# A change to a kernel

A Trainium2 kernel in Tile for eight cores. Each change is traced through the code before it is run; then its result is given, and at the end why.

## The inputs

From the reference program:

~~~python
kernel_name = 'mk_xattn_seq_d1_seqx_r4_64a91f'
~~~

The reference program's inputs, by name, type and shape, before any split over the cores:

~~~text
x: bfloat16 [16, 112, 320]
ctx_2048: bfloat16 [16, 375, 512]
fside_S_0: bfloat16 [112]
L0_xattn_W_q: bfloat16 [320, 320]
L0_xattn_W_k: bfloat16 [512, 320]
L0_xattn_W_v: bfloat16 [512, 320]
L0_xattn_W_k_ip: bfloat16 [512, 320]
L0_xattn_W_v_ip: bfloat16 [512, 320]
L0_xattn_W_out: bfloat16 [320, 320]
L0_xattn_b_out: bfloat16 [320]
~~~

## The kernel

This version passes the check below.

~~~python
from contextlib import ExitStack
from concourse import mybir
from concourse.libnrt import (
    PhysicalAddress,
    get_dma_mask_from_physical,
    logical_to_physical_core_id,
)
F32 = mybir.dt.float32
BF = mybir.dt.bfloat16
ACT = mybir.ActivationFunctionType
ALU = mybir.AluOpType
AX = mybir.AxisListType
ET = mybir.EngineType
S, C, E, H, DH, T, NIP = 112, 320, 512, 20, 16, 371, 4
TB = 124
NT = (124, 124, 123)
VW_ = 21
CH = 4
CW = CH * S
CS = (128, 128, 64)
LSC = 2.0 ** 20
GROUPS = [list(range(8))]
def input_shard_spec():
    b8 = ("core_a", "core_b", "hbm")
    return {"x": (b8, None, None), "ctx_2048": (b8, None, None)}
def kernel(tc, ins, outs):
    nc = tc.nc
    x, ctx, fside = ins["x"], ins["ctx_2048"], ins["fside_S_0"]
    W = {k: ins["L0_xattn_" + k] for k in ("W_q", "W_k", "W_v", "W_k_ip", "W_v_ip", "W_out", "b_out")}
    out = outs[0]
    PE, V, A, G, SP = nc.tensor, nc.vector, nc.scalar, nc.gpsimd, nc.sync
    with ExitStack() as st:
        sb = st.enter_context(tc.sbuf_pool(name="sb", bufs=1))
        ps_s = st.enter_context(tc.psum_pool(name="ps_s", bufs=2))
        ps_q = st.enter_context(tc.psum_pool(name="ps_q", bufs=1))
        ps_y = st.enter_context(tc.psum_pool(name="ps_y", bufs=2))
        ps_m = st.enter_context(tc.psum_pool(name="ps_m", bufs=2))
        ps_r = st.enter_context(tc.psum_pool(name="ps_r", bufs=1))
        def t(shape, dt, name):
            return sb.tile(shape, dt, name=name)
        def bank(kind, shape, dt=F32):
            return {"s": ps_s, "y": ps_y, "m": ps_m, "r": ps_r, "q": ps_q}[kind].tile(shape, dt, name=kind)
        cx = [t([TB, 3, E], BF, f"cx{b}") for b in range(2)]
        ip_sb = t([8, E], BF, "ip_sb")
        wk = t([128, 4, C], BF, "wk")
        wv = t([128, 4, C + 8], BF, "wv")
        wki = t([128, 4, C], BF, "wki")
        wvi = t([128, 4, C], BF, "wvi")
        wq = t([80, 4, C], BF, "wq")
        wo = t([128, 3, C], BF, "wo")
        x_sb = t([S, 2, C], BF, "x_sb")
        bb = t([1, C], BF, "bb")
        fs_b = t([S, 1], BF, "fs_b")
        fs = t([S, 1], F32, "fs")
        wz = t([128, 512], BF, "wz")
        ident = t([128, 128], BF, "ident")
        m8 = t([128, 8], F32, "m8")
        sel = t([128, CH, CH], BF, "sel")
        onr = t([1, S], BF, "onr")
        NPT = 3
        PT = [t([TB, 3, CW + 16], BF, f"PT{i}") for i in range(NPT)]
        PR = [t([TB, 3, CW + 16], BF, f"PR{i}") for i in range(NPT)]
        kT = [t([128, 3, 3 * TB], BF, f"kT{b}") for b in range(2)]
        qb = [t([128, 3, 8, S], BF, f"qb{b}") for b in range(2)]
        va = [t([TB, 3, H, VW_], BF, f"va{b}") for b in range(2)]
        gat = [t([S, 7, C], BF, f"gat{b}") for b in range(2)]
        cT = [t([128, 4, 3 * TB], BF, f"cT{b}") for b in range(2)]
        U = [[t([TB, 3 * TB], BF, f"U{b}{i}") for i in range(3)] for b in range(2)]
        xT = t([80, 4, 2 * S], BF, "xT")
        qT = t([128, 3, 2 * S], BF, "qT")
        ipn = t([8, E], BF, "ipn")
        sq = t([8, E], F32, "sq")
        n2 = t([8, 1], F32, "n2")
        ipT = t([128, 4, 8], BF, "ipT")
        bdk = t([128, 3, 2, 8, 4], BF, "bdk")
        bdv = t([128, 3, 2, 8, 4], BF, "bdv")
        aip = t([S, 2, 80], F32, "aip")
        VWt = [t([80, C], BF, f"VW{b}") for b in range(2)]
        osb = [t([S, C], BF, f"osb{b}") for b in range(2)]
        oview = out.rearrange("(r b) s c -> b s r c", b=2)
        def w512(w):
            return w[:, :].rearrange("(k p) c -> p k c", p=128)
        R, Q = {}, {}
        held = {}
        def setup():
            cv = [ctx[b, 0:372, :].rearrange("(p j) e -> p j e", j=3) for b in range(2)]
            A.preload_act_table_set("natural_log_exp_and_others")
            SP.dma_start(out=cx[0][:, 0, :], in_=cv[0][:, 0, :])
            SP.dma_start(out=cx[0][:, 1:3, :], in_=cv[0][:, 1:3, :])
            SP.dma_start(out=x_sb[:, 0, :], in_=x[0, :, :])
            SP.dma_start(out=wq[:], in_=W["W_q"][:, :].rearrange("(k p) c -> p k c", p=80))
            for b in range(2):
                SP.dma_start(out=ip_sb[4 * b:4 * b + 4, :], in_=ctx[b, 371:375, :])
            SP.dma_start(out=wk[:], in_=w512(W["W_k"]))
            SP.dma_start(out=x_sb[:, 1, :], in_=x[1, :, :])
            SP.dma_start(out=wv[:, :, 0:C], in_=w512(W["W_v"]))
            SP.dma_start(out=cx[1][:], in_=cv[1])
            SP.dma_start(out=wki[:], in_=w512(W["W_k_ip"]))
            SP.dma_start(out=wvi[:], in_=w512(W["W_v_ip"]))
            SP.dma_start(out=wo[:, 0:2, :], in_=W["W_out"][0:256, :].rearrange("(k p) c -> p k c", p=128))
            SP.dma_start(out=wo[0:64, 2, :], in_=W["W_out"][256:320, :])
            V.memset(wz[:], 0.0)
            pz = bank("y", [128, 512])
            for _ in range(4):
                PE.matmul(pz[:], lhsT=wz[:, 0:128], rhs=wz[:], start=True, stop=True)
            G.memset(ident[:], 1.0)
            G.affine_select(out=ident[:], in_=ident[:], pattern=[[-1, 128]], compare_op=ALU.is_equal,
                            fill=0.0, base=0, channel_multiplier=1)
            G.memset(m8[:], DH ** -0.5)
            G.affine_select(out=m8[:], in_=m8[:], pattern=[[-16, 8]], compare_op=ALU.is_ge,
                            fill=0.0, base=0, channel_multiplier=1)
            G.affine_select(out=m8[:], in_=m8[:], pattern=[[16, 8]], compare_op=ALU.is_ge,
                            fill=0.0, base=15, channel_multiplier=-1)
            G.dma_start(out=fs_b[:], in_=fside[:].unsqueeze(1))
            G.dma_start(out=bb[:], in_=W["b_out"][:].unsqueeze(0))
            for i in range(NPT):
                G.memset(PT[i][:, :, CW:CW + 16], 0.0)
                G.memset(PR[i][:, :, CW:CW + 16], 0.0)
            for b in range(2):
                G.memset(va[b][:, :, :, 16:17], 1.0)
                G.memset(kT[b][64:128, 2, :], 0.0)
                G.memset(qb[b][64:128, 2, :, :].bitcast(F32), 0.0)
            G.memset(sel[:], 0.0)
            G.memset(sel[:].rearrange("p a b -> p (a b)")[:, 0:CH * CH:CH + 1], 1.0)
            G.memset(onr[:], 1.0)
            G.memset(gat[0][:].bitcast(F32), 0.0)
            G.memset(gat[1][:].bitcast(F32), 0.0)
            held["cc"] = st.enter_context(tc.collective(replica_groups=GROUPS, shared_outs=[g[:] for g in gat], sems=2))
            G.tensor_copy(out=fs[:], in_=fs_b[:])
        def ctr_half(b, pc, half, js=(0, 1, 2)):
            for j in js:
                for k in (2 * half, 2 * half + 1):
                    PE.transpose(pc[half][:, k % 2, j * TB:(j + 1) * TB], cx[b][:, j, 128 * k:128 * (k + 1)], ident[0:TB, 0:TB])
        def cev(b, pc, half, eng):
            (V.tensor_copy if eng is V else A.copy)(out=cT[b][:, 2 * half:2 * half + 2, :], in_=pc[half][:])
        def xtrans(b, kind="m"):
            bs = slice(b * S, (b + 1) * S)
            px = bank(kind, [80, 4, S], BF)
            for k in range(4):
                PE.transpose(px[:, k, :], x_sb[:, b, 80 * k:80 * k + 80], ident[0:S, 0:S])
            V.tensor_copy(out=xT[:, :, bs], in_=px[:])
        def qproj(b, kind="m"):
            bs = slice(b * S, (b + 1) * S)
            pq = bank(kind, [128, 3, S])
            for i in range(3):
                for k in range(4):
                    PE.matmul(pq[0:CS[i], i, :], lhsT=wq[:, k, 128 * i:128 * i + CS[i]], rhs=xT[:, k, bs],
                              start=k == 0, stop=k == 3)
            A.copy(out=qT[:, 0:2, bs], in_=pq[:, 0:2, :])
            A.copy(out=qT[0:64, 2, bs], in_=pq[0:64, 2, :])
        def qblk(b, i, eng, h0=0, h1=8):
            bs = slice(b * S, (b + 1) * S)
            n = CS[i]
            h1 = min(h1, n // 16)
            eng.tensor_tensor(out=qb[b][0:n, i, h0:h1, :], in0=qT[0:n, i, bs].unsqueeze(1).broadcast_to([n, h1 - h0, S]),
                              in1=m8[0:n, h0:h1].unsqueeze(2).broadcast_to([n, h1 - h0, S]), op=ALU.mult)
        def kproj(b, i, kind="m"):
            pk = bank(kind, [128, 3 * TB])
            for k in range(4):
                PE.matmul(pk[0:CS[i]], lhsT=wk[:, k, 128 * i:128 * i + CS[i]], rhs=cT[b][:, k, :], start=k == 0, stop=k == 3)
            A.copy(out=kT[b][0:CS[i], i, :], in_=pk[0:CS[i]])
        def gram(b, i, kind="m"):
            pg = held["pg", b, i] = bank(kind, [TB, 3 * TB])
            for k in range(4):
                PE.matmul(pg[:, i * TB:], lhsT=cT[b][:, k, i * TB:(i + 1) * TB], rhs=cT[b][:, k, i * TB:], start=k == 0, stop=k == 3)
        def gevac(b, i):
            pg = held["pg", b, i]
            V.tensor_copy(out=U[b][i][:, i * TB:(i + 1) * TB], in_=pg[:, i * TB:(i + 1) * TB])
            if i < 2:
                A.mul(out=U[b][i][:, (i + 1) * TB:], in_=pg[:, (i + 1) * TB:], mul=2.0)
        def gram_(b, i):
            gram(b, i)
            gevac(b, i)
        def vproj(b, j, kind="m"):
            pv = bank(kind, [TB, C + 8])
            for k in range(4):
                PE.matmul(pv[:], lhsT=cT[b][:, k, j * TB:(j + 1) * TB], rhs=wv[:, k, :], start=k == 0, stop=k == 3)
            A.copy(out=va[b][:, j, :, 0:16], in_=pv[:, 0:C].rearrange("p (h d) -> p h d", d=16))
            V.tensor_copy(out=va[b][:, j, :, 17:21], in_=pv[:, C + 4 * b:C + 4 * b + 4].unsqueeze(1).broadcast_to([TB, H, 4]))
        def ip_sq():
            A.activation(out=sq[:], in_=ip_sb[:], func=ACT.Square, accum_out=n2[:])
        def ip_ln():
            V.tensor_scalar(out=n2[:], in0=n2[:], scalar1=1e-24, scalar2=None, op0=ALU.max)
            A.activation(out=n2[:], in_=n2[:], func=ACT.Ln, scale=LSC)
            A.activation(out=n2[:], in_=n2[:], func=ACT.Exp, scale=-0.5)
        def ip_nrm():
            V.tensor_scalar(out=ipn[:], in0=ip_sb[:], scalar1=n2[:], scalar2=0.5 * LSC, op0=ALU.mult, op1=ALU.mult)
        def ip_trans(kind="m"):
            pt = bank(kind, [128, 8, 8], BF)
            for k in range(4):
                PE.transpose(pt[:, k, :], ip_sb[:, 128 * k:128 * (k + 1)], ident[0:8, 0:8])
                PE.transpose(pt[:, 4 + k, :], ipn[:, 128 * k:128 * (k + 1)], ident[0:8, 0:8])
            V.tensor_copy(out=wv[:, :, C:C + 8], in_=pt[:, 4:8, :])
            V.tensor_copy(out=ipT[:], in_=pt[:, 0:4, :])
        def ip_kv(wt, bd, kind="m"):
            pk = bank(kind, [128, 3, 2, 4])
            for i in range(3):
                for k in range(4):
                    PE.matmul(pk[0:CS[i], i], lhsT=wt[:, k, 128 * i:128 * i + CS[i]], rhs=ipT[:, k, :], start=k == 0, stop=k == 3)
            for i in range(3):
                n, nh = CS[i], CS[i] // 16
                V.tensor_tensor(out=bd[0:n, i, :, 0:nh, :], in0=pk[0:n, i].unsqueeze(2).broadcast_to([n, 2, nh, 4]),
                                in1=m8[0:n, 0:nh].unsqueeze(1).unsqueeze(3).broadcast_to([n, 2, nh, 4]), op=ALU.mult)
        def ip_score(b, kind="m"):
            pa = bank(kind, [S, 80])
            for i in range(3):
                n, nh = CS[i], CS[i] // 16
                PE.matmul(pa[:, 32 * i:32 * i + 4 * nh], lhsT=qT[0:n, i, b * S:(b + 1) * S], rhs=bdk[0:n, i, b, 0:nh, :], start=True, stop=True)
            V.tensor_copy(out=aip[:, b, :], in_=pa[:])
        def ip_vw(b, kind="m"):
            pw = bank(kind, [80, C])
            for i in range(3):
                n, nh = CS[i], CS[i] // 16
                PE.matmul(pw[32 * i:32 * i + 4 * nh, :], lhsT=bdv[0:n, i, b, 0:nh, :], rhs=wo[0:n, i, :], start=True, stop=True)
            A.mul(out=VWt[b][:], in_=pw[:], mul=DH ** 0.5)
        def score(b, c, nb, j):
            i, half = c // 2, c % 2
            s_ = bank("s", [128, 512])
            PE.matmul(s_[0:NT[j], 0:CW], lhsT=kT[b][:, i, j * TB:j * TB + NT[j]],
                      rhs=qb[b][:, i, 4 * half:4 * half + 4, :], start=True, stop=True)
            A.activation(out=PT[nb][0:NT[j], j, 0:CW], in_=s_[0:NT[j], 0:CW], func=ACT.Exp)
        def ymul(b, nb, j):
            P_, Q_ = PT[nb], PR[nb]
            y_ = bank("y", [128, 512])
            for i2 in range(j + 1):
                PE.matmul(y_[0:NT[j], 0:CW], lhsT=U[b][i2][0:NT[i2], j * TB:j * TB + NT[j]],
                          rhs=P_[0:NT[i2], i2, 0:CW], start=i2 == 0, stop=i2 == j)
            V.tensor_tensor(out=Q_[0:NT[j], j, 0:CW], in0=y_[0:NT[j], 0:CW], in1=P_[0:NT[j], j, 0:CW], op=ALU.mult)
        def pv_(b, c, nb):
            for hh in range(CH):
                h = CH * c + hh
                for j in range(3):
                    PE.matmul(R[b][:, h * VW_:(h + 1) * VW_], lhsT=PT[nb][0:NT[j], j, hh * S:hh * S + 128],
                              rhs=va[b][0:NT[j], j, h, :], start=j == 0, stop=j == 2)
        def presum(nb):
            Q_ = PR[nb]
            G.tensor_tensor(out=Q_[:, 0, 0:CW], in0=Q_[:, 0, 0:CW], in1=Q_[:, 1, 0:CW], op=ALU.add)
            G.tensor_tensor(out=Q_[0:NT[2], 0, 0:CW], in0=Q_[0:NT[2], 0, 0:CW], in1=Q_[0:NT[2], 2, 0:CW], op=ALU.add)
        def nsq(b, c, nb, js, first=True, last=True):
            for j in js:
                for hh in range(CH):
                    PE.matmul(Q["q"][:, b, CH * c:CH * c + CH], lhsT=PR[nb][0:NT[j], j, hh * S:hh * S + 128], rhs=sel[0:NT[j], hh, :],
                              start=first and j == js[0] and hh == 0, stop=last and j == js[-1] and hh == CH - 1)
        tl = [dict() for _ in range(2)]
        def rview(b):
            return R[b][0:S, 0:420].rearrange("p (h w) -> p h w", w=VW_)
        def tail_r0():
            d = tl[0]
            rs = d["rs"] = t([S, H, VW_], F32, "rs0")
            A.copy(out=rs[:], in_=rview(0))
        def tail_z(b):
            d = tl[b]
            ez = d["ez"] = t([S, H], F32, f"ez{b}")
            rz = d["rz"] = t([S, H], F32, f"rz{b}")
            if b == 0:
                zc = d["rs"][:, :, 16:21]
            else:
                zt = t([S, H, 5], F32, f"zc{b}")
                zc = zt[:]
                V.tensor_copy(out=zc, in_=rview(b)[:, :, 16:21])
            d["z"], d["g"] = zc[:, :, 0], zc[:, :, 1:5]
            V.scalar_tensor_tensor(out=ez[:], in0=d["z"], scalar=1e-24, in1=d["z"], op0=ALU.mult, op1=ALU.mult)
            if b == 0:
                V.reciprocal(out=rz[:], in_=d["z"])
        def tail_a(b):
            d = tl[b]
            rz = d["rz"]
            at = d["at"] = t([S, H, DH], BF, f"at{b}")
            if b == 1:
                V.reciprocal(out=rz[:], in_=d["z"])
            src = rview(b) if b else d["rs"]
            (V if b else G).tensor_tensor(out=at[:], in0=src[:, :, 0:16], in1=rz[:].unsqueeze(2).broadcast_to([S, H, DH]), op=ALU.mult)
        def tail_w(b):
            d = tl[b]
            w_ = d["w"] = t([S, H], F32, f"w{b}")
            V.tensor_tensor(out=w_[:], in0=Q["q"][0:S, b, :], in1=d["ez"][:], op=ALU.max)
        def tail_ln(b):
            w_ = tl[b]["w"]
            A.activation(out=w_[:], in_=w_[:], func=ACT.Ln, scale=LSC)
            A.activation(out=w_[:], in_=w_[:], func=ACT.Exp, scale=-0.5)
        def tail_at(b, kind="m"):
            d = tl[b]
            aT = d["aT"] = t([128, 3, S], BF, f"aT{b}")
            pa = bank(kind, [128, 3, S], BF)
            for i in range(3):
                PE.transpose(pa[0:CS[i], i, :], d["at"][:, 8 * i:8 * i + CS[i] // 16, :], ident[0:S, 0:S])
            A.copy(out=aT[:, 0:2, :], in_=pa[:, 0:2, :])
            A.copy(out=aT[0:64, 2, :], in_=pa[0:64, 2, :])
        def tail_c1(b):
            d = tl[b]
            fu = d["fu"] = t([S, H, 4], F32, f"fu{b}")
            V.tensor_tensor(out=fu[:], in0=d["g"], in1=d["w"][:].unsqueeze(2).broadcast_to([S, H, 4]), op=ALU.mult)
        def tail_c2(b):
            fu = tl[b]["fu"]
            V.tensor_tensor(out=fu[:], in0=fu[:], in1=aip[:, b, :].rearrange("p (h n) -> p h n", n=4), op=ALU.add)
        def tail_c3(b):
            d = tl[b]
            mx = d["mx"] = t([S, H], F32, f"mx{b}")
            V.tensor_reduce(out=mx[:], in_=d["fu"][:], axis=AX.X, op=ALU.max)
        def tail_c4(b):
            d = tl[b]
            fu = d["fu"]
            V.tensor_tensor(out=fu[:], in0=fu[:], in1=d["mx"][:].unsqueeze(2).broadcast_to([S, H, 4]), op=ALU.subtract)
        def tail_ex(b):
            fu = tl[b]["fu"]
            A.activation(out=fu[:], in_=fu[:], func=ACT.Exp)
        def tail_d1(b):
            d = tl[b]
            sm = d["sm"] = t([S, H], F32, f"sm{b}")
            V.tensor_reduce(out=sm[:], in_=d["fu"][:], axis=AX.X, op=ALU.add)
        def tail_d2(b):
            sm = tl[b]["sm"]
            V.reciprocal(out=sm[:], in_=sm[:])
        def tail_d3(b):
            d = tl[b]
            pb = d["pb"] = t([S, H, 4], BF, f"pb{b}")
            V.scalar_tensor_tensor(out=pb[:], in0=d["fu"][:], scalar=fs[:], in1=d["sm"][:].unsqueeze(2).broadcast_to([S, H, 4]),
                                   op0=ALU.mult, op1=ALU.mult)
        def tail_pt(b, kind="m"):
            d = tl[b]
            pp = bank(kind, [80, S], BF)
            PE.transpose(pp[:], d["pb"][:], ident[0:S, 0:S])
            pbT = d["pbT"] = t([80, S], BF, f"pbT{b}")
            V.tensor_copy(out=pbT[:], in_=pp[:])
        def tail_o(b, kind="m"):
            d = tl[b]
            po = d["po"] = bank(kind, [S, C])
            PE.matmul(po[:], lhsT=ident[0:S, 0:S], rhs=x_sb[:, b, :], start=True, stop=False)
            PE.matmul(po[:], lhsT=onr[:], rhs=bb[:], start=False, stop=False)
            for i in range(3):
                PE.matmul(po[:], lhsT=d["aT"][0:CS[i], i, :], rhs=wo[0:CS[i], i, :], start=False, stop=False)
        def tail_e(b):
            d = tl[b]
            po = d["po"]
            PE.matmul(po[:], lhsT=d["pbT"][:], rhs=VWt[b][:], start=False, stop=True)
            if b == 0:
                A.copy(out=osb[b][:], in_=po[:])
            else:
                V.tensor_copy(out=osb[b][:], in_=po[:])
        def send(b):
            cc = held["cc"]
            recv = cc.sems[b]
            for arm in tc.SwitchCoreId([ET.Pool]):
                base = arm.logical - arm.logical % 8
                rank = arm.logical % 8
                phys = [logical_to_physical_core_id(base + r, arm.node_id_4, trn_type="TRN2") for r in range(8)]
                assert phys[rank] == arm.pa.phys
                if rank == 0:
                    cc.wait_entry_barrier(synchronizes=[gat[b][:]])
                    n = sum(bin(get_dma_mask_from_physical(phys[r], phys[0])).count("1") for r in range(1, 8))
                    cc.wait_inc(recv, n, acquire=[gat[b][:]])
                else:
                    pa = PhysicalAddress.from_phys(phys[0], node_id=arm.node_id_4)
                    cc.remote_dma(gat[b][:, rank - 1, :], osb[b][:], remote_sem=recv, pid=pa.pnc, routing_id=pa.rid,
                                  dma_engine_mask=get_dma_mask_from_physical(phys[rank], phys[0]))
            SP.dma_start(out=oview[b][:, 0, :], in_=osb[b][:])
            SP.dma_start(out=oview[b][:, 1:8, :], in_=gat[b][:])
        with tc.manual_schedule(engines={ET.PE, ET.DVE, ET.Activation, ET.Pool, ET.SP}):
            setup()
            pc0 = [bank("s", [128, 2, 3 * TB], BF) for _ in range(2)]
            ctr_half(0, pc0, 0, (0,))
            ctr_half(0, pc0, 1, (0,))
            ctr_half(0, pc0, 0, (1, 2))
            cev(0, pc0, 0, V)
            ctr_half(0, pc0, 1, (1, 2))
            cev(0, pc0, 1, A)
            ip_sq()
            xtrans(0, "m")
            gram(0, 0, "y")
            qproj(0, "m")
            ip_ln()
            qblk(0, 0, V, 0, 4)
            gevac(0, 0)
            ip_nrm()
            kproj(0, 0, "r")
            gram(0, 1, "y")
            gram(0, 2, "q")
            xtrans(1, "m")
            gevac(0, 1)
            gevac(0, 2)
            score(0, 0, 0, 0)
            score(0, 0, 0, 1)
            qproj(1, "y")
            qblk(0, 0, V, 4, 8)
            ip_trans("q")
            kproj(0, 1, "m")
            score(0, 0, 0, 2)
            vproj(0, 0, "r")
            for i in range(3):
                qblk(1, i, G)
            vproj(0, 1, "m")
            qblk(0, 1, V)
            vproj(0, 2, "y")
            def f_ct1(half):
                if half == 0:
                    held["pc"] = [bank("m", [128, 2, 3 * TB], BF) for i in range(2)]
                ctr_half(1, held["pc"], half)
                cev(1, held["pc"], half, (V, A)[half])
            fill = {
                (0, 1): lambda: qblk(0, 2, V),
                (1, 0): lambda: f_ct1(0),
                (1, 2): lambda: f_ct1(1),
                (1, 3): lambda: kproj(0, 2),
                (2, 0): lambda: kproj(1, 0),
                (2, 2): lambda: gram_(1, 0),
                (3, 0): lambda: gram_(1, 1),
                (3, 2): lambda: gram_(1, 2),
                (3, 3): lambda: vproj(1, 0),
                (4, 0): lambda: vproj(1, 1),
                (4, 2): lambda: vproj(1, 2),
                (4, 3): tail_r0,
                (5, 0): lambda: kproj(1, 1),
                (5, 1): lambda: (tail_z(0), tail_a(0)),
                (5, 2): lambda: ip_kv(wki, bdk),
                (5, 3): lambda: ip_score(0),
                (6, 0): lambda: (tail_w(0), kproj(1, 2)),
                (6, 1): lambda: tail_ln(0),
                (6, 2): lambda: (tail_c1(0), ip_kv(wvi, bdv)),
                (6, 3): lambda: tail_c2(0),
                (7, 0): lambda: (tail_c3(0), ip_score(1)),
                (7, 1): lambda: tail_c4(0),
                (7, 2): lambda: (tail_at(0), tail_ex(0)),
                (7, 3): lambda: tail_d1(0),
                (8, 0): lambda: (ip_vw(0), tail_d2(0)),
                (8, 1): lambda: tail_d3(0),
                (8, 3): lambda: tail_pt(0),
            }
            Q["q"] = bank("q", [128, 2, H])
            seq = [(b, c) for b in range(2) for c in range(5)]
            for n, (b, c) in enumerate(seq):
                nb = n % NPT
                last = n + 1 == len(seq)
                def slot(k):
                    if (n, k) in fill:
                        fill[n, k]()
                def nxt(j):
                    if not last:
                        score(*seq[n + 1], (n + 1) % NPT, j)
                if c == 0:
                    R[b] = bank("r", [128, 512])
                ymul(b, nb, 0)
                nxt(0)
                slot(0)
                ymul(b, nb, 1)
                slot(1)
                nxt(1)
                if not last:
                    pv_(b, c, nb)
                    slot(2)
                    nxt(2)
                    ymul(b, nb, 2)
                if n > 0:
                    b0, c0 = seq[n - 1]
                    nsq(b0, c0, (n - 1) % NPT, (0,))
                if not last:
                    presum(nb)
                    slot(3)
            ymul(1, nb, 2)
            nsq(1, 4, nb, (0, 1), last=False)
            pv_(1, 4, nb)
            tail_z(1)
            nsq(1, 4, nb, (2,), first=False)
            tail_w(1)
            tail_ln(1)
            tail_o(0)
            tail_e(0)
            send(0)
            tail_a(1)
            ip_vw(1)
            tail_at(1)
            tail_c1(1)
            tail_c2(1)
            tail_c3(1)
            tail_c4(1)
            tail_ex(1)
            tail_o(1)
            tail_d1(1)
            tail_d2(1)
            tail_d3(1)
            tail_pt(1)
            tail_e(1)
            send(1)
~~~

## The check

Each version is built for the chip and then run in the instruction-level simulator with its race detector on. The run must end, and the outputs must be finite and agree with the reference within bounds. A version can fail by a data race, a semaphore race, a deadlock, NaN or inf, wrong values, a read of memory that it has not written, or a refusal by the build. The simulator fills memory that was never written with NaN and refuses most reads of bytes that still belong to an earlier tile. Tile gives a tile its slot at its first write; tiles of one tag take their slots in the order in which the code first writes them, while other ready work may be reordered; a deadlock over slots is found when the kernel is built. The race detector takes semaphore waits and drains, with what follows from them, as order. Queue order serves between TensorE's matmuls and transposes, except in the row-tile case below; on another engine it does not order a compute instruction's write after an earlier compute instruction's read, whatever the distance. It also counts as data races, when nothing orders them, two engines on one PSUM bank and 32-partition quadrant, reads included; two matmuls from different row tiles of one tiling mode into one bank and quadrant; and two Pool instructions in which different Q7 cores both read or both write the same 16 partitions, the cores being counted from each operand's start partition. A wait on an engine's compute instruction covers its earlier compute instructions. Most reads of SBUF or PSUM bytes last written under another tensor's name are refused, padding included.

## Change 1, to the kernel above

~~~diff
--- before.py
+++ after.py
@@ -32,14 +32,12 @@
     with ExitStack() as st:
         sb = st.enter_context(tc.sbuf_pool(name="sb", bufs=1))
         ps_s = st.enter_context(tc.psum_pool(name="ps_s", bufs=2))
-        ps_q = st.enter_context(tc.psum_pool(name="ps_q", bufs=1))
-        ps_y = st.enter_context(tc.psum_pool(name="ps_y", bufs=2))
-        ps_m = st.enter_context(tc.psum_pool(name="ps_m", bufs=2))
+        ps_y = st.enter_context(tc.psum_pool(name="ps_y", bufs=3))
         ps_r = st.enter_context(tc.psum_pool(name="ps_r", bufs=1))
         def t(shape, dt, name):
             return sb.tile(shape, dt, name=name)
         def bank(kind, shape, dt=F32):
-            return {"s": ps_s, "y": ps_y, "m": ps_m, "r": ps_r, "q": ps_q}[kind].tile(shape, dt, name=kind)
+            return {"s": ps_s, "y": ps_y, "r": ps_r}[kind].tile(shape, dt, name=kind)
         cx = [t([TB, 3, E], BF, f"cx{b}") for b in range(2)]
         ip_sb = t([8, E], BF, "ip_sb")
         wk = t([128, 4, C], BF, "wk")
@@ -55,13 +53,14 @@
         wz = t([128, 512], BF, "wz")
         ident = t([128, 128], BF, "ident")
         m8 = t([128, 8], F32, "m8")
+        m2 = t([128, 2], F32, "m2")
         sel = t([128, CH, CH], BF, "sel")
         onr = t([1, S], BF, "onr")
-        NPT = 3
+        NPT, NPR = 4, 3
         PT = [t([TB, 3, CW + 16], BF, f"PT{i}") for i in range(NPT)]
-        PR = [t([TB, 3, CW + 16], BF, f"PR{i}") for i in range(NPT)]
-        kT = [t([128, 3, 3 * TB], BF, f"kT{b}") for b in range(2)]
-        qb = [t([128, 3, 8, S], BF, f"qb{b}") for b in range(2)]
+        PR = [t([TB, 3, CW + 16], BF, f"PR{i}") for i in range(NPR)]
+        kT = [t([128, 3, 3 * TB + 4], BF, f"kT{b}") for b in range(2)]
+        qb = [t([128, 3, 2, S], BF, f"qb{b}") for b in range(2)]
         va = [t([TB, 3, H, VW_], BF, f"va{b}") for b in range(2)]
         gat = [t([S, 7, C], BF, f"gat{b}") for b in range(2)]
         cT = [t([128, 4, 3 * TB], BF, f"cT{b}") for b in range(2)]
@@ -74,13 +73,19 @@
         ipT = t([128, 4, 8], BF, "ipT")
         bdk = t([128, 3, 2, 8, 4], BF, "bdk")
         bdv = t([128, 3, 2, 8, 4], BF, "bdv")
+        nsv = t([S, 2, H], F32, "nsv")
+        rs = [t([S, H, VW_], F32, f"rs{b}") for b in range(2)]
+        ez = [t([S, H], F32, f"ez{b}") for b in range(2)]
+        rz = [t([S, H], F32, f"rz{b}") for b in range(2)]
+        at = [t([S, H, DH], BF, f"at{b}") for b in range(2)]
+        aT = [t([128, 3, S], BF, f"aT{b}") for b in range(2)]
         aip = t([S, 2, 80], F32, "aip")
         VWt = [t([80, C], BF, f"VW{b}") for b in range(2)]
         osb = [t([S, C], BF, f"osb{b}") for b in range(2)]
         oview = out.rearrange("(r b) s c -> b s r c", b=2)
         def w512(w):
             return w[:, :].rearrange("(k p) c -> p k c", p=128)
-        R, Q = {}, {}
+        R = {}
         held = {}
         def setup():
             cv = [ctx[b, 0:372, :].rearrange("(p j) e -> p j e", j=3) for b in range(2)]
@@ -100,6 +105,7 @@
             SP.dma_start(out=wo[:, 0:2, :], in_=W["W_out"][0:256, :].rearrange("(k p) c -> p k c", p=128))
             SP.dma_start(out=wo[0:64, 2, :], in_=W["W_out"][256:320, :])
             V.memset(wz[:], 0.0)
+            V.tensor_reduce(out=m2[:], in_=m8[:].rearrange("p (k s) -> p s k", s=2), axis=AX.X, op=ALU.add)
             pz = bank("y", [128, 512])
             for _ in range(4):
                 PE.matmul(pz[:], lhsT=wz[:, 0:128], rhs=wz[:], start=True, stop=True)
@@ -113,13 +119,11 @@
                             fill=0.0, base=15, channel_multiplier=-1)
             G.dma_start(out=fs_b[:], in_=fside[:].unsqueeze(1))
             G.dma_start(out=bb[:], in_=W["b_out"][:].unsqueeze(0))
-            for i in range(NPT):
-                G.memset(PT[i][:, :, CW:CW + 16], 0.0)
-                G.memset(PR[i][:, :, CW:CW + 16], 0.0)
+            for p_ in PT + PR:
+                G.memset(p_[:, :, CW:CW + 16], 0.0)
             for b in range(2):
                 G.memset(va[b][:, :, :, 16:17], 1.0)
-                G.memset(kT[b][64:128, 2, :], 0.0)
-                G.memset(qb[b][64:128, 2, :, :].bitcast(F32), 0.0)
+                G.memset(kT[b][:, :, 3 * TB:], 0.0)
             G.memset(sel[:], 0.0)
             G.memset(sel[:].rearrange("p a b -> p (a b)")[:, 0:CH * CH:CH + 1], 1.0)
             G.memset(onr[:], 1.0)
@@ -133,13 +137,13 @@
                     PE.transpose(pc[half][:, k % 2, j * TB:(j + 1) * TB], cx[b][:, j, 128 * k:128 * (k + 1)], ident[0:TB, 0:TB])
         def cev(b, pc, half, eng):
             (V.tensor_copy if eng is V else A.copy)(out=cT[b][:, 2 * half:2 * half + 2, :], in_=pc[half][:])
-        def xtrans(b, kind="m"):
+        def xtrans(b, kind="y"):
             bs = slice(b * S, (b + 1) * S)
             px = bank(kind, [80, 4, S], BF)
             for k in range(4):
                 PE.transpose(px[:, k, :], x_sb[:, b, 80 * k:80 * k + 80], ident[0:S, 0:S])
             V.tensor_copy(out=xT[:, :, bs], in_=px[:])
-        def qproj(b, kind="m"):
+        def qproj(b, kind="y"):
             bs = slice(b * S, (b + 1) * S)
             pq = bank(kind, [128, 3, S])
             for i in range(3):
@@ -148,18 +152,17 @@
                               start=k == 0, stop=k == 3)
             A.copy(out=qT[:, 0:2, bs], in_=pq[:, 0:2, :])
             A.copy(out=qT[0:64, 2, bs], in_=pq[0:64, 2, :])
-        def qblk(b, i, eng, h0=0, h1=8):
+        def qblk(b, eng, i0, i1):
             bs = slice(b * S, (b + 1) * S)
-            n = CS[i]
-            h1 = min(h1, n // 16)
-            eng.tensor_tensor(out=qb[b][0:n, i, h0:h1, :], in0=qT[0:n, i, bs].unsqueeze(1).broadcast_to([n, h1 - h0, S]),
-                              in1=m8[0:n, h0:h1].unsqueeze(2).broadcast_to([n, h1 - h0, S]), op=ALU.mult)
-        def kproj(b, i, kind="m"):
+            n, m = CS[i0], i1 - i0
+            eng.tensor_tensor(out=qb[b][0:n, i0:i1], in0=qT[0:n, i0:i1, bs].unsqueeze(2).broadcast_to([n, m, 2, S]),
+                              in1=m2[0:n, :].unsqueeze(1).unsqueeze(3).broadcast_to([n, m, 2, S]), op=ALU.mult)
+        def kproj(b, i, kind="y"):
             pk = bank(kind, [128, 3 * TB])
             for k in range(4):
                 PE.matmul(pk[0:CS[i]], lhsT=wk[:, k, 128 * i:128 * i + CS[i]], rhs=cT[b][:, k, :], start=k == 0, stop=k == 3)
-            A.copy(out=kT[b][0:CS[i], i, :], in_=pk[0:CS[i]])
-        def gram(b, i, kind="m"):
+            A.copy(out=kT[b][0:CS[i], i, 0:3 * TB], in_=pk[0:CS[i]])
+        def gram(b, i, kind="y"):
             pg = held["pg", b, i] = bank(kind, [TB, 3 * TB])
             for k in range(4):
                 PE.matmul(pg[:, i * TB:], lhsT=cT[b][:, k, i * TB:(i + 1) * TB], rhs=cT[b][:, k, i * TB:], start=k == 0, stop=k == 3)
@@ -171,7 +174,7 @@
         def gram_(b, i):
             gram(b, i)
             gevac(b, i)
-        def vproj(b, j, kind="m"):
+        def vproj(b, j, kind="y"):
             pv = bank(kind, [TB, C + 8])
             for k in range(4):
                 PE.matmul(pv[:], lhsT=cT[b][:, k, j * TB:(j + 1) * TB], rhs=wv[:, k, :], start=k == 0, stop=k == 3)
@@ -185,14 +188,14 @@
             A.activation(out=n2[:], in_=n2[:], func=ACT.Exp, scale=-0.5)
         def ip_nrm():
             V.tensor_scalar(out=ipn[:], in0=ip_sb[:], scalar1=n2[:], scalar2=0.5 * LSC, op0=ALU.mult, op1=ALU.mult)
-        def ip_trans(kind="m"):
+        def ip_trans(kind="y"):
             pt = bank(kind, [128, 8, 8], BF)
             for k in range(4):
                 PE.transpose(pt[:, k, :], ip_sb[:, 128 * k:128 * (k + 1)], ident[0:8, 0:8])
                 PE.transpose(pt[:, 4 + k, :], ipn[:, 128 * k:128 * (k + 1)], ident[0:8, 0:8])
             V.tensor_copy(out=wv[:, :, C:C + 8], in_=pt[:, 4:8, :])
             V.tensor_copy(out=ipT[:], in_=pt[:, 0:4, :])
-        def ip_kv(wt, bd, kind="m"):
+        def ip_kv(wt, bd, kind="y"):
             pk = bank(kind, [128, 3, 2, 4])
             for i in range(3):
                 for k in range(4):
@@ -201,95 +204,95 @@
                 n, nh = CS[i], CS[i] // 16
                 V.tensor_tensor(out=bd[0:n, i, :, 0:nh, :], in0=pk[0:n, i].unsqueeze(2).broadcast_to([n, 2, nh, 4]),
                                 in1=m8[0:n, 0:nh].unsqueeze(1).unsqueeze(3).broadcast_to([n, 2, nh, 4]), op=ALU.mult)
-        def ip_score(b, kind="m"):
+        def ip_score(b, kind="y"):
             pa = bank(kind, [S, 80])
             for i in range(3):
                 n, nh = CS[i], CS[i] // 16
                 PE.matmul(pa[:, 32 * i:32 * i + 4 * nh], lhsT=qT[0:n, i, b * S:(b + 1) * S], rhs=bdk[0:n, i, b, 0:nh, :], start=True, stop=True)
             V.tensor_copy(out=aip[:, b, :], in_=pa[:])
-        def ip_vw(b, kind="m"):
+        def ip_vw(b, kind="y"):
             pw = bank(kind, [80, C])
             for i in range(3):
                 n, nh = CS[i], CS[i] // 16
                 PE.matmul(pw[32 * i:32 * i + 4 * nh, :], lhsT=bdv[0:n, i, b, 0:nh, :], rhs=wo[0:n, i, :], start=True, stop=True)
             A.mul(out=VWt[b][:], in_=pw[:], mul=DH ** 0.5)
-        def score(b, c, nb, j):
-            i, half = c // 2, c % 2
-            s_ = bank("s", [128, 512])
-            PE.matmul(s_[0:NT[j], 0:CW], lhsT=kT[b][:, i, j * TB:j * TB + NT[j]],
-                      rhs=qb[b][:, i, 4 * half:4 * half + 4, :], start=True, stop=True)
-            A.activation(out=PT[nb][0:NT[j], j, 0:CW], in_=s_[0:NT[j], 0:CW], func=ACT.Exp)
-        def ymul(b, nb, j):
-            P_, Q_ = PT[nb], PR[nb]
-            y_ = bank("y", [128, 512])
+        seq = [(b, c) for b in range(2) for c in range(5)]
+        def score(ns, js):
+            tiles = {n: bank("s", [128, 2, 512]) for n in ns}
+            for j in js:
+                o = (j - js[0]) * 2 * S
+                for n in ns:
+                    b, c = seq[n]
+                    for p in range(2):
+                        r = 64 * (c % 2) + 32 * p
+                        PE.matmul(tiles[n][:, p, o:o + 2 * S], lhsT=kT[b][r:r + 32, c // 2, j * TB:j * TB + 128],
+                                  rhs=qb[b][r:r + 32, c // 2, :, :], start=True, stop=True)
+            for n in ns:
+                for j in js:
+                    o = (j - js[0]) * 2 * S
+                    A.activation(out=PT[n % NPT][0:NT[j], j, 0:CW].rearrange("p (a f) -> p a f", a=2),
+                                 in_=tiles[n][0:NT[j], :, o:o + 2 * S], func=ACT.Exp)
+        def ymul(n, j, kind="y"):
+            b, c = seq[n]
+            P_, Q_ = PT[n % NPT], PR[n % NPR]
+            y_ = bank(kind, [128, 512])
             for i2 in range(j + 1):
                 PE.matmul(y_[0:NT[j], 0:CW], lhsT=U[b][i2][0:NT[i2], j * TB:j * TB + NT[j]],
                           rhs=P_[0:NT[i2], i2, 0:CW], start=i2 == 0, stop=i2 == j)
             V.tensor_tensor(out=Q_[0:NT[j], j, 0:CW], in0=y_[0:NT[j], 0:CW], in1=P_[0:NT[j], j, 0:CW], op=ALU.mult)
-        def pv_(b, c, nb):
+        def pv_(n):
+            b, c = seq[n]
             for hh in range(CH):
                 h = CH * c + hh
                 for j in range(3):
-                    PE.matmul(R[b][:, h * VW_:(h + 1) * VW_], lhsT=PT[nb][0:NT[j], j, hh * S:hh * S + 128],
+                    PE.matmul(R[b][:, h * VW_:(h + 1) * VW_], lhsT=PT[n % NPT][0:NT[j], j, hh * S:hh * S + 128],
                               rhs=va[b][0:NT[j], j, h, :], start=j == 0, stop=j == 2)
-        def presum(nb):
-            Q_ = PR[nb]
+        def presum(n):
+            Q_ = PR[n % NPR]
             G.tensor_tensor(out=Q_[:, 0, 0:CW], in0=Q_[:, 0, 0:CW], in1=Q_[:, 1, 0:CW], op=ALU.add)
             G.tensor_tensor(out=Q_[0:NT[2], 0, 0:CW], in0=Q_[0:NT[2], 0, 0:CW], in1=Q_[0:NT[2], 2, 0:CW], op=ALU.add)
-        def nsq(b, c, nb, js, first=True, last=True):
+        def nsq(n, js, first=True, last=True):
+            if first:
+                held["q"] = bank("y", [128, CH])
             for j in js:
                 for hh in range(CH):
-                    PE.matmul(Q["q"][:, b, CH * c:CH * c + CH], lhsT=PR[nb][0:NT[j], j, hh * S:hh * S + 128], rhs=sel[0:NT[j], hh, :],
+                    PE.matmul(held["q"][:], lhsT=PR[n % NPR][0:NT[j], j, hh * S:hh * S + 128], rhs=sel[0:NT[j], hh, :],
                               start=first and j == js[0] and hh == 0, stop=last and j == js[-1] and hh == CH - 1)
+        def nsq_out(n):
+            b, c = seq[n]
+            V.tensor_copy(out=nsv[:, b, CH * c:CH * c + CH], in_=held["q"][0:S, :])
         tl = [dict() for _ in range(2)]
-        def rview(b):
-            return R[b][0:S, 0:420].rearrange("p (h w) -> p h w", w=VW_)
-        def tail_r0():
-            d = tl[0]
-            rs = d["rs"] = t([S, H, VW_], F32, "rs0")
-            A.copy(out=rs[:], in_=rview(0))
-        def tail_z(b):
-            d = tl[b]
-            ez = d["ez"] = t([S, H], F32, f"ez{b}")
-            rz = d["rz"] = t([S, H], F32, f"rz{b}")
-            if b == 0:
-                zc = d["rs"][:, :, 16:21]
-            else:
-                zt = t([S, H, 5], F32, f"zc{b}")
-                zc = zt[:]
-                V.tensor_copy(out=zc, in_=rview(b)[:, :, 16:21])
-            d["z"], d["g"] = zc[:, :, 0], zc[:, :, 1:5]
-            V.scalar_tensor_tensor(out=ez[:], in0=d["z"], scalar=1e-24, in1=d["z"], op0=ALU.mult, op1=ALU.mult)
-            if b == 0:
-                V.reciprocal(out=rz[:], in_=d["z"])
-        def tail_a(b):
-            d = tl[b]
-            rz = d["rz"]
-            at = d["at"] = t([S, H, DH], BF, f"at{b}")
-            if b == 1:
-                V.reciprocal(out=rz[:], in_=d["z"])
-            src = rview(b) if b else d["rs"]
-            (V if b else G).tensor_tensor(out=at[:], in0=src[:, :, 0:16], in1=rz[:].unsqueeze(2).broadcast_to([S, H, DH]), op=ALU.mult)
-        def tail_w(b):
-            d = tl[b]
-            w_ = d["w"] = t([S, H], F32, f"w{b}")
-            V.tensor_tensor(out=w_[:], in0=Q["q"][0:S, b, :], in1=d["ez"][:], op=ALU.max)
+        def tail_r(b, h0, h1):
+            A.copy(out=rs[b][:, h0:h1], in_=R[b][0:S, h0 * VW_:h1 * VW_].rearrange("p (h w) -> p h w", w=VW_))
+        def tail_ez(b, h0, h1):
+            z = rs[b][:, h0:h1, 16]
+            V.scalar_tensor_tensor(out=ez[b][:, h0:h1], in0=z, scalar=1e-24, in1=z, op0=ALU.mult, op1=ALU.mult)
+        def tail_rz(b, h0, h1):
+            V.reciprocal(out=rz[b][:, h0:h1], in_=rs[b][:, h0:h1, 16])
+        def tail_a(b, h0, h1, eng):
+            eng.tensor_tensor(out=at[b][:, h0:h1], in0=rs[b][:, h0:h1, 0:16],
+                              in1=rz[b][:, h0:h1].unsqueeze(2).broadcast_to([S, h1 - h0, DH]), op=ALU.mult)
+        def tail_w(b, h0, h1, src):
+            d = tl[b]
+            if "w" not in d:
+                d["w"] = t([S, H], F32, f"w{b}")
+            V.tensor_tensor(out=d["w"][:, h0:h1], in0=src, in1=ez[b][:, h0:h1], op=ALU.max)
         def tail_ln(b):
             w_ = tl[b]["w"]
             A.activation(out=w_[:], in_=w_[:], func=ACT.Ln, scale=LSC)
             A.activation(out=w_[:], in_=w_[:], func=ACT.Exp, scale=-0.5)
-        def tail_at(b, kind="m"):
-            d = tl[b]
-            aT = d["aT"] = t([128, 3, S], BF, f"aT{b}")
-            pa = bank(kind, [128, 3, S], BF)
-            for i in range(3):
-                PE.transpose(pa[0:CS[i], i, :], d["at"][:, 8 * i:8 * i + CS[i] // 16, :], ident[0:S, 0:S])
-            A.copy(out=aT[:, 0:2, :], in_=pa[:, 0:2, :])
-            A.copy(out=aT[0:64, 2, :], in_=pa[0:64, 2, :])
+        def tail_at(b, i0, i1):
+            pa = bank("y", [128, 3, S], BF)
+            for i in range(i0, i1):
+                PE.transpose(pa[0:CS[i], i, :], at[b][:, 8 * i:8 * i + CS[i] // 16, :], ident[0:S, 0:S])
+            if i0 == 0:
+                A.copy(out=aT[b][:, 0:2, :], in_=pa[:, 0:2, :])
+            if i1 == 3:
+                A.copy(out=aT[b][0:64, 2, :], in_=pa[0:64, 2, :])
         def tail_c1(b):
             d = tl[b]
             fu = d["fu"] = t([S, H, 4], F32, f"fu{b}")
-            V.tensor_tensor(out=fu[:], in0=d["g"], in1=d["w"][:].unsqueeze(2).broadcast_to([S, H, 4]), op=ALU.mult)
+            V.tensor_tensor(out=fu[:], in0=rs[b][:, :, 17:21], in1=d["w"][:].unsqueeze(2).broadcast_to([S, H, 4]), op=ALU.mult)
         def tail_c2(b):
             fu = tl[b]["fu"]
             V.tensor_tensor(out=fu[:], in0=fu[:], in1=aip[:, b, :].rearrange("p (h n) -> p h n", n=4), op=ALU.add)
@@ -316,19 +319,19 @@
             pb = d["pb"] = t([S, H, 4], BF, f"pb{b}")
             V.scalar_tensor_tensor(out=pb[:], in0=d["fu"][:], scalar=fs[:], in1=d["sm"][:].unsqueeze(2).broadcast_to([S, H, 4]),
                                    op0=ALU.mult, op1=ALU.mult)
-        def tail_pt(b, kind="m"):
+        def tail_pt(b, kind="y"):
             d = tl[b]
             pp = bank(kind, [80, S], BF)
             PE.transpose(pp[:], d["pb"][:], ident[0:S, 0:S])
             pbT = d["pbT"] = t([80, S], BF, f"pbT{b}")
             V.tensor_copy(out=pbT[:], in_=pp[:])
-        def tail_o(b, kind="m"):
-            d = tl[b]
-            po = d["po"] = bank(kind, [S, C])
+        def tail_o(b):
+            po = tl[b]["po"] = bank("s", [S, C])
             PE.matmul(po[:], lhsT=ident[0:S, 0:S], rhs=x_sb[:, b, :], start=True, stop=False)
             PE.matmul(po[:], lhsT=onr[:], rhs=bb[:], start=False, stop=False)
-            for i in range(3):
-                PE.matmul(po[:], lhsT=d["aT"][0:CS[i], i, :], rhs=wo[0:CS[i], i, :], start=False, stop=False)
+        def tail_oa(b, i0, i1):
+            for i in range(i0, i1):
+                PE.matmul(tl[b]["po"][:], lhsT=aT[b][0:CS[i], i, :], rhs=wo[0:CS[i], i, :], start=False, stop=False)
         def tail_e(b):
             d = tl[b]
             po = d["po"]
@@ -357,7 +360,8 @@
             SP.dma_start(out=oview[b][:, 1:8, :], in_=gat[b][:])
         with tc.manual_schedule(engines={ET.PE, ET.DVE, ET.Activation, ET.Pool, ET.SP}):
             setup()
-            pc0 = [bank("s", [128, 2, 3 * TB], BF) for _ in range(2)]
+            pt = bank("s", [128, 2, 1024], BF)
+            pc0 = [pt[:, h_, 0:6 * TB].rearrange("p (k f) -> p k f", k=2) for h_ in range(2)]
             ctr_half(0, pc0, 0, (0,))
             ctr_half(0, pc0, 1, (0,))
             ctr_half(0, pc0, 0, (1, 2))
@@ -365,115 +369,119 @@
             ctr_half(0, pc0, 1, (1, 2))
             cev(0, pc0, 1, A)
             ip_sq()
-            xtrans(0, "m")
-            gram(0, 0, "y")
-            qproj(0, "m")
+            xtrans(0)
+            gram(0, 0)
+            qproj(0)
             ip_ln()
-            qblk(0, 0, V, 0, 4)
+            qblk(0, V, 0, 2)
+            kproj(0, 0, "r")
             gevac(0, 0)
             ip_nrm()
-            kproj(0, 0, "r")
-            gram(0, 1, "y")
-            gram(0, 2, "q")
-            xtrans(1, "m")
+            gram(0, 1)
+            gram(0, 2)
+            xtrans(1)
             gevac(0, 1)
             gevac(0, 2)
-            score(0, 0, 0, 0)
-            score(0, 0, 0, 1)
-            qproj(1, "y")
-            qblk(0, 0, V, 4, 8)
-            ip_trans("q")
-            kproj(0, 1, "m")
-            score(0, 0, 0, 2)
+            qproj(1)
+            score((0, 1), (0, 1))
+            qblk(0, V, 2, 3)
+            ip_trans()
+            qblk(1, G, 0, 2)
+            qblk(1, G, 2, 3)
             vproj(0, 0, "r")
-            for i in range(3):
-                qblk(1, i, G)
-            vproj(0, 1, "m")
-            qblk(0, 1, V)
-            vproj(0, 2, "y")
+            vproj(0, 1)
+            vproj(0, 2)
+            score((0, 1), (2,))
             def f_ct1(half):
                 if half == 0:
-                    held["pc"] = [bank("m", [128, 2, 3 * TB], BF) for i in range(2)]
+                    held["pc"] = [bank("y", [128, 2, 3 * TB], BF) for i in range(2)]
                 ctr_half(1, held["pc"], half)
                 cev(1, held["pc"], half, (V, A)[half])
             fill = {
-                (0, 1): lambda: qblk(0, 2, V),
-                (1, 0): lambda: f_ct1(0),
-                (1, 2): lambda: f_ct1(1),
-                (1, 3): lambda: kproj(0, 2),
-                (2, 0): lambda: kproj(1, 0),
-                (2, 2): lambda: gram_(1, 0),
-                (3, 0): lambda: gram_(1, 1),
-                (3, 2): lambda: gram_(1, 2),
-                (3, 3): lambda: vproj(1, 0),
-                (4, 0): lambda: vproj(1, 1),
+                (0, 0): lambda: kproj(0, 1),
+                (0, 2): lambda: f_ct1(0),
+                (0, 3): lambda: f_ct1(1),
+                (1, 0): lambda: score((2, 3), (0, 1)),
+                (1, 1): lambda: kproj(0, 2),
+                (1, 2): lambda: kproj(1, 0),
+                (1, 3): lambda: score((2, 3), (2,)),
+                (2, 0): lambda: gram_(1, 0),
+                (2, 2): lambda: gram_(1, 1),
+                (3, 0): lambda: (score((4,), (0, 1)), score((4,), (2,))),
+                (3, 1): lambda: gram_(1, 2),
+                (3, 2): lambda: vproj(1, 0),
+                (4, 0): lambda: score((5, 6), (0, 1)),
+                (4, 1): lambda: vproj(1, 1),
                 (4, 2): lambda: vproj(1, 2),
-                (4, 3): tail_r0,
+                (4, 3): lambda: (tail_r(0, 0, 20), score((5, 6), (2,))),
                 (5, 0): lambda: kproj(1, 1),
-                (5, 1): lambda: (tail_z(0), tail_a(0)),
+                (5, 1): lambda: (tail_ez(0, 0, 20), tail_rz(0, 0, 20), tail_a(0, 0, 20, G)),
                 (5, 2): lambda: ip_kv(wki, bdk),
                 (5, 3): lambda: ip_score(0),
-                (6, 0): lambda: (tail_w(0), kproj(1, 2)),
-                (6, 1): lambda: tail_ln(0),
+                (6, 0): lambda: (tail_w(0, 0, 20, nsv[:, 0, :]), score((7, 8), (0, 1))),
+                (6, 1): lambda: (tail_ln(0), kproj(1, 2)),
                 (6, 2): lambda: (tail_c1(0), ip_kv(wvi, bdv)),
-                (6, 3): lambda: tail_c2(0),
+                (6, 3): lambda: (tail_c2(0), score((7, 8), (2,))),
                 (7, 0): lambda: (tail_c3(0), ip_score(1)),
                 (7, 1): lambda: tail_c4(0),
-                (7, 2): lambda: (tail_at(0), tail_ex(0)),
+                (7, 2): lambda: (tail_at(0, 0, 3), tail_ex(0)),
                 (7, 3): lambda: tail_d1(0),
-                (8, 0): lambda: (ip_vw(0), tail_d2(0)),
+                (8, 0): lambda: (score((9,), (0, 1)), score((9,), (2,)), tail_d2(0)),
                 (8, 1): lambda: tail_d3(0),
-                (8, 3): lambda: tail_pt(0),
+                (8, 2): lambda: ip_vw(0),
+                (8, 3): lambda: (tail_pt(0), tail_r(1, 0, 16)),
             }
-            Q["q"] = bank("q", [128, 2, H])
-            seq = [(b, c) for b in range(2) for c in range(5)]
-            for n, (b, c) in enumerate(seq):
-                nb = n % NPT
-                last = n + 1 == len(seq)
+            for n in range(9):
                 def slot(k):
                     if (n, k) in fill:
                         fill[n, k]()
-                def nxt(j):
-                    if not last:
-                        score(*seq[n + 1], (n + 1) % NPT, j)
-                if c == 0:
-                    R[b] = bank("r", [128, 512])
-                ymul(b, nb, 0)
-                nxt(0)
+                if n % 5 == 0:
+                    R[n // 5] = bank("r", [128, 512])
+                ymul(n, 0)
                 slot(0)
-                ymul(b, nb, 1)
+                ymul(n, 1)
                 slot(1)
-                nxt(1)
-                if not last:
-                    pv_(b, c, nb)
-                    slot(2)
-                    nxt(2)
-                    ymul(b, nb, 2)
+                pv_(n)
+                slot(2)
+                ymul(n, 2)
                 if n > 0:
-                    b0, c0 = seq[n - 1]
-                    nsq(b0, c0, (n - 1) % NPT, (0,))
-                if not last:
-                    presum(nb)
-                    slot(3)
-            ymul(1, nb, 2)
-            nsq(1, 4, nb, (0, 1), last=False)
-            pv_(1, 4, nb)
-            tail_z(1)
-            nsq(1, 4, nb, (2,), first=False)
-            tail_w(1)
+                    nsq(n - 1, (0,))
+                    nsq_out(n - 1)
+                presum(n)
+                slot(3)
+            ymul(9, 0)
+            tail_ez(1, 0, 16)
+            tail_rz(1, 0, 16)
+            tail_a(1, 0, 16, G)
+            ymul(9, 1)
+            tail_o(1)
+            ymul(9, 2)
+            pv_(9)
+            tail_r(1, 16, 20)
+            nsq(8, (0,))
+            nsq_out(8)
+            tail_w(1, 0, 16, nsv[:, 1, 0:16])
+            tail_at(1, 0, 2)
+            nsq(9, (0, 1), last=False)
+            nsq(9, (2,), first=False)
+            tail_ez(1, 16, 20)
+            tail_w(1, 16, 20, held["q"][0:S, :])
             tail_ln(1)
-            tail_o(0)
-            tail_e(0)
-            send(0)
-            tail_a(1)
             ip_vw(1)
-            tail_at(1)
+            tail_rz(1, 16, 20)
+            tail_a(1, 16, 20, V)
+            tail_oa(1, 0, 2)
+            tail_at(1, 2, 3)
             tail_c1(1)
             tail_c2(1)
             tail_c3(1)
             tail_c4(1)
             tail_ex(1)
-            tail_o(1)
+            tail_o(0)
+            tail_oa(0, 0, 3)
+            tail_e(0)
+            send(0)
+            tail_oa(1, 2, 3)
             tail_d1(1)
             tail_d2(1)
             tail_d3(1)
~~~

### Trace

1. Inventory, in diff order.
- Pools: `ps_q` and `ps_m` go, `ps_y` gets bufs=3, and `bank` maps s, y and r only.
- New `m2` [128,2]. NPT is 4 with NPR 3, `kT` is 376 columns wide, `qb` shrinks to [128,3,2,S].
- `nsv`, `rs`, `ez`, `rz`, `at` and `aT` become up-front tiles, and `Q` goes.
- `setup`: a `V.tensor_reduce` from `m8` to `m2` is added after `V.memset(wz[:], 0.0)`. The pad memsets cover `PT + PR` and the four extra `kT` columns. The memsets of `kT`/`qb` rows 64:128 of chunk 2 go.
- Helpers default to "y". `qblk` uses `m2`, and `kproj` writes columns 0:372.
- `score` issues K=32 row tiles into a two-bank "s" tile. `ymul`, `pv_`, `presum` and `nsq` take n, and `nsq_out` is new.
- The tail is split by head range, and `po` moves to tag "s".
- The main program has a new order of fills, a loop of nine, and a new end section.

2. PSUM space. An "s" tile `[128, 2, 512]` in F32 is 4096 bytes, two banks, times two bufs = 4. "y" takes 3 and "r" takes 1, total 8 of 8. `pt` as `[128, 2, 1024]` BF is also 4096 bytes. This fits exactly.

3. SBUF space. A fourth PT adds 3·464·2 = 2784 bytes per partition, while each `qb` drops from 3·8·112·2 = 5376 to 1344, saving 8064 over two. The new tail tiles mostly replace ones made in the tail. No growth worth a sum.

4. The new name `m2`: who writes what it reads, and when? The added line is `V.tensor_reduce(out=m2[:], in_=m8[:].rearrange("p (k s) -> p s k", s=2), ...)`, directly after `V.memset(wz[:], 0.0)` and before `pz = bank("y", [128, 512])`. The writers of `m8` are `G.memset(m8[:], DH ** -0.5)` and two `G.affine_select` lines. They stand below `pz`, its four matmuls and the two lines for `ident`. The added read therefore comes first in code order, and the tile is created just before `setup` with no writer at all.

5. Could an ordering rule bring the Pool writes in front? Dependencies are drawn from accesses traced so far, in the order of the code. At the reduce, the history of `m8` is empty, so there is no read-after-write edge. The later `G.memset(m8[:])` could only get a write-after-read edge on the reduce, which pins the wrong order. `manual_schedule` lists DVE and Pool, and the reduce is the second DVE instruction. A slot is also given at first write, so at this read `m8` has none. Either the read is refused, or it takes never-written bytes, which the simulator holds as NaN.

6. Does a later line rewrite `m2`? None does. `qblk` uses `m2[0:n, :]` as in1 for every `qb` block, so a NaN would flow through `score` and Exp into everything. Had `m8` been ready, m2[p,s] would be 0.25 where (p//16)%2 == s, which is the right two-head mask for a 32-row block. The formula is sound and only its place is wrong.

7. Row tiles in `score`. For ns=(0,1), c=0 gives r=0,32 and c=1 gives r=64,96. Each (n, p) has its own bank, and both j of one bank use the same row tile (offsets 0 and 224, 448 columns). Do two row tiles meet in one bank? Within a call, no. On slot reuse, the Activation reads of the old tile stand between, since the new tile must await release. The Trainium skill's PSUM page names two row tiles in one bank and quadrant as the collision, and this layout avoids it.

8. Operand extents. For j=2 the slice is 248:376, inside 376, and the pad is written by `G.memset(kT[b][:, :, 3 * TB:], 0.0)`. For c=4, r is 0 and 32 in chunk 2, so rows 64:128 there are never read. The removed memsets are not missed. `qblk(.., 2, 3)` writes rows 0:64, exactly those read.

9. Head order. In bank p, two heads of 112 columns go to PT columns 224p onward, so hh = 2p+s, matching `hh * S`. In `pv_`, hh=3 reads 336:464, padded by the memset of `PT + PR`.

10. PT and PR rotation. `score((4,))` at (3,0) overwrites PT[0] after `pv_(0)`. (4,0) writes PT[1] and PT[2], whose last readers are trips 1 and 2. (6,0) writes PT[3] and PT[0], last read in trips 3 and 4. (8,0) writes PT[1] after trip 5. PR[n%3] is rewritten at `ymul(n, 0)`, and its `nsq(n-3)` was issued in trip n-2. Every reader stands earlier in code, so no cycle or lost data appears.

11. The "y" tag with three bufs. At (0,2) `held["pc"]` makes two tiles, but pc[1] is first written at (0,3), after `ymul(0, 2)`. Each tile's reader follows it in code. In the end section `held["q"]` is read by `tail_w(1, 16, 20, ...)` before `ip_vw(1)` takes a bank. "s" then holds `po` of 1 and `po` of 0 together, two of two. No deadlock is seen.

12. `R[1]` is read by `tail_r(1, 0, 16)` at (8,3), then `pv_(9)` writes the same bank in other columns. Heads 0–15 were complete after `pv_(8)`, and Tile serializes a same-bank pair of engines. `tail_r(1, 16, 20)` follows `pv_(9)`. `nsv[:, 0, :]` is full once trip 5 runs `nsq_out(4)`, before (6,0).

13. Weighing. The pool reshaping, row tiles and rotations hold on paper. The reduce of `m8` ahead of its only writers is certain on every schedule and is met almost at the start. It shows first as a read of unwritten memory, with NaN only a consequence if that read were let through. The forecast is a failure by that read.

Verdict before the run: it reads memory that it has not written, or goes out of bounds (chance of passing: 3 in 100).

### Result

The version read memory that it had not written, or went out of bounds.

~~~text
concourse.bass_interp.WorkerFailure: Worker process crashed during simulation: 1 (exit code 1), 2 (exit code 1), 3 (exit code 1), 4 (exit code 1), 5 (exit code 1), 6 (exit code 1), 7 (exit code 1), 8 (exit code 1)
Worker 1 raised RuntimeError: Attempt to read data for sbuf tensor m8_121 (id: 21) accessed memory that's uninitialized
(The other workers' errors are in this exception's `raised`, and on stderr.)
~~~

## Trying a fix

Step 4 already found this fault: `m8_121` in the message is the tile `m8`, read uninitialized by the added `V.tensor_reduce` into `m2`. The repair must put that read below both `G.affine_select` calls on `m8`.

~~~diff
--- before.py
+++ after.py
@@ -106,5 +106,4 @@
             SP.dma_start(out=wo[0:64, 2, :], in_=W["W_out"][256:320, :])
             V.memset(wz[:], 0.0)
-            V.tensor_reduce(out=m2[:], in_=m8[:].rearrange("p (k s) -> p s k", s=2), axis=AX.X, op=ALU.add)
             pz = bank("y", [128, 512])
             for _ in range(4):
@@ -118,4 +117,5 @@
             G.affine_select(out=m8[:], in_=m8[:], pattern=[[16, 8]], compare_op=ALU.is_ge,
                             fill=0.0, base=15, channel_multiplier=-1)
+            V.tensor_reduce(out=m2[:], in_=m8[:].rearrange("p (k s) -> p s k", s=2), axis=AX.X, op=ALU.add)
             G.dma_start(out=fs_b[:], in_=fside[:].unsqueeze(1))
             G.dma_start(out=bb[:], in_=W["b_out"][:].unsqueeze(0))
~~~

The reduce now follows the memset and both selects of `m8`, so Tile makes DVE wait for Pool, and `m2` gets the two-head mask before any `qblk`. No tile or byte is added. The early crash may have hidden a fault in the new `score` row tiles, the three "y" slots or the split tail, but steps 7 to 12 find each reader placed before reuse, so a pass is likely. Chance of passing: 86 in 100.

The patched version passed the check.

The pass confirms that `m2` is now built after the writes of `m8`; the patched version was not run on a chip. The patch cures the fault and adds only the wait that the read needs. It gives up no part of the change, but later DVE work such as `cev(0, pc0, 0, V)` now queues behind that wait on Pool. A line just before `qblk(0, V, 0, 2)` would also serve.

## Why change 1 failed

Tile draws a dependency only from accesses already traced, and a read with no earlier write gets no wait. The stated check supplies the rule that such a read is refused; the code supplies the order. Before the change, `m8` was read outside `setup()` only in `qblk` and `ip_kv`, both called after `setup()` had issued all its writers.

A chip would be harmed too (not run). The reduce would sum whatever bytes lay in `m8`, no later line rewrites `m2`, and both `qblk` calls per batch multiply by it, so every matmul in `score` would be built on a mask made from those bytes, which is right only if their sums happen to be those of the values of `m8`.

The trace in hindsight. The forecast was right. Steps 4 and 5 decided it, and both hold. Step 5 left open whether the read is refused or returns NaN; the run settles that it is refused. The space figures recount correctly, among them eight PSUM banks and 8064 bytes saved on `qb`, as does the `PT` rotation up to 9 % 4 = 1. Step 11 found no deadlock over slots by reading; the patched version keeps those lines and ran to the end.

To carry over. When a change adds a read of an existing tile, such as a constant derived from it during setup, find every write whose values the read needs and check that the read stands after the last of them in the code, because Tile draws the wait only from writes it has already traced.
